# Residual cross-attention over eight batches by nested Winograd block products

A Trainium2 kernel in Tile, and a series of changes to it. Each change is traced through the code, then its result is given.

For each of eight batches the kernel projects queries from `x1` and keys from `x2`, forms scores with keys on the partitions, and takes a softmax over the 1024 keys with the maximum subtracted. The product of `x2` with the exponentials, and then the product of the value weights with that result, are both computed as seven-product Winograd schemes over 2×2 blocks, some of whose products are split the same way once more. TensorE runs the products into PSUM banks `a` and `c` and the `sc` tiles; VectorE and ScalarE form the operand sums, exponentials and evictions; GpSimd does the reductions across partitions and issues the accumulating DMAs. `period` interleaves the end of one batch with the start of the next, and Tile derives the semaphores from the tile accesses in code order, while the `bufs` of each tag decide when a slot is reused.

## The inputs

The reference program's inputs, by name, type and shape:

~~~text
x: float32 [8, 512, 1024]
ctx_2048: float32 [8, 512, 1024]
L0_xattn_Wq: float32 [64, 512]
L0_xattn_bq: float32 [64]
L0_xattn_Wk: float32 [64, 512]
L0_xattn_bk: float32 [64]
L0_xattn_Wv: float32 [512, 512]
L0_xattn_bv: float32 [512]
~~~

## The kernel

This version passes the check below.

~~~python
from contextlib import ExitStack
import concourse.bass as bass
import concourse.tile as tile
from concourse import mybir
from concourse.bass import ts
from concourse.bass_isa import ReduceOp
from concourse._compat import with_exitstack
F32 = mybir.dt.float32
AF = mybir.ActivationFunctionType
ALU = mybir.AluOpType
@with_exitstack
def kernel_body(
    ctx: ExitStack,
    tc: tile.TileContext,
    x1: bass.AP,
    x2: bass.AP,
    x2T: bass.AP,
    wqk: bass.AP,
    bqk: bass.AP,
    wvT: bass.AP,
    bv: bass.AP,
    out: bass.AP,
):
    nc = tc.nc
    P = 128
    B, C, N = x1.shape
    D = wqk.shape[3]
    CT = C // P
    H = 512
    MH = N // P // 2
    WARM = 12
    lo, hi = slice(0, D), slice(D, 2 * D)
    const = ctx.enter_context(tc.tile_pool(name="const", bufs=1))
    sb = ctx.enter_context(tc.tile_pool(name="sb", bufs=1))
    dram = ctx.enter_context(
        tc.tile_pool(name="dram", bufs=2, space=bass.MemoryType.DRAM)
    )
    ps_s = ctx.enter_context(
        tc.tile_pool(name="ps_s", bufs=2, space=bass.MemoryType.PSUM)
    )
    ps_a = ctx.enter_context(
        tc.tile_pool(name="ps_a", bufs=1, space=bass.MemoryType.PSUM)
    )
    wqk_sb = const.tile([P, 2, CT, D], F32, name="wqk_sb")
    bqk_sb = const.tile([P, 2], F32, name="bqk_sb")
    wq_sb, wk_sb = wqk_sb[:, 0], wqk_sb[:, 1]
    bq_sb, bk_sb = bqk_sb[:, 0:1], bqk_sb[:, 1:2]
    bv_sb = const.tile([P, CT], F32, name="bv_sb")
    w = {
        k: const.tile([P, 2, C // 2], F32, name=f"w_{k}")
        for k in ("11", "12", "21", "22", "S1", "S2", "S4")
    }
    def load_values():
        for r in range(2):
            for k in range(2):
                nc.sync.dma_start(w[f"{r + 1}{k + 1}"], wvT[r, k])
    def left_sums(a, *ks):
        for k in ks:
            if k == "S3":
                nc.vector.tensor_tensor(a["21"], a["11"], a["21"], ALU.subtract)
                a["S3"] = a["21"]
            elif k == "S4":
                nc.vector.tensor_tensor(a[k], a["12"], a["S2"], ALU.add)
            else:
                x, y, op = {"S1": ("21", "22", ALU.add), "S2": ("11", "S1", ALU.subtract)}[k]
                nc.vector.tensor_tensor(a[k], a[x], a[y], op)
    def value_sums(*ks):
        for k in ks:
            out, x, y, op = {
                "S1": ("S1", "21", "22", ALU.add),
                "S2": ("S2", "S1", "11", ALU.subtract),
                "S3": ("21", "11", "21", ALU.subtract),
                "S4": ("S4", "12", "S2", ALU.subtract),
            }[k]
            nc.vector.tensor_tensor(w[out], w[x], w[y], op)
        w["S3"] = w["21"]
    class Batch:
        def __init__(self, b):
            self.b = b
            self.a, self.e, self.t, self.y, self.o = {}, {}, {}, {}, {}
            self.mx, self.top, self.den, self.few, self.rden, self.row = {}, {}, {}, {}, {}, {}
            self.tmp, self.bank = {}, {}
            self.inner = {}
    def load_x(s, x):
        s.x = sb.tile([P, CT, N], F32, tag="x", name=f"x_{s.b}_{x.tensor.name}")
        for c in range(CT):
            nc.sync.dma_start(s.x[:, c, :], x[s.b, ts(c, P), :])
    def load_a(s, *ks):
        for k in ks:
            s.a[k] = sb.tile(
                [P, MH, C // 2], F32, tag=f"a{k}", name=f"a{k}_{s.b}", bufs=1 + (k[0] == "2")
            )
            nc.sync.dma_start(s.a[k], x2T[s.b, int(k[0]) - 1, int(k[1]) - 1])
    def sum_a(s, *ks):
        for k in ks:
            if k != "S3":
                s.a[k] = sb.tile([P, MH, C // 2], F32, tag=f"a{k}", name=f"a{k}_{s.b}")
        left_sums(s.a, *ks)
    def begin_s1(s):
        s.a["S1"] = sb.tile([P, MH, C // 2], F32, tag="aS1", name=f"aS1_{s.b}")
        nc.sync.dma_start(s.a["S1"], x2T[s.b, 1, 0])
    def end_s1(s):
        nc.gpsimd.dma_start(s.a["S1"], x2T[s.b, 1, 1], accum_op=ALU.add)
    def negate(s, k):
        if k == "S2":
            s.a[k] = sb.tile([P, MH, C // 2], F32, tag="aS2", name=f"aS2_{s.b}")
        else:
            s.a[k] = s.a["21"]
        nc.scalar.mul(s.a[k], s.a["S1" if k == "S2" else "21"], -1.0)
    def add_11(s, k):
        nc.gpsimd.dma_start(s.a[k], x2T[s.b, 0, 0], accum_op=ALU.add)
    def project(s, nm, w_sb, bank=None):
        if bank:
            ps = ps_a.tile([P, H], F32, tag=bank, name=f"ps_{nm}_{s.b}")
        else:
            ps = ps_s.tile([P, 2, H], F32, tag="sc", name=f"ps_{nm}_{s.b}")[:, 0, :]
        for c in range(CT):
            for h, r in ((0, lo), (1, hi)):
                nc.tensor.matmul(
                    ps[r, :],
                    w_sb[:, c, :],
                    s.x[:, c, ts(h, H)],
                    start=(c == 0),
                    stop=(c == CT - 1),
                )
        return ps
    def queries(s, bank=None):
        ps = project(s, "q", wq_sb, bank)
        s.q = sb.tile([P, N], F32, tag="q", name=f"q_{s.b}", bufs=2)
        def evict():
            halves = ((0, lo, hi), (1, hi, lo))
            for h, r, o in halves:
                nc.scalar.activation(
                    s.q[r, ts(h, H)], ps[r, :], AF.Identity, bias=bq_sb[r, :]
                )
            for h, r, o in halves:
                nc.sync.dma_start(s.q[o, ts(h, H)], s.q[r, ts(h, H)])
        return evict
    def keys(s, bank=None):
        ps = project(s, "k", wk_sb, bank)
        s.k = sb.tile([P, H], F32, tag="k", name=f"k_{s.b}", bufs=2)
        nc.scalar.activation(s.k, ps, AF.Identity, bias=bk_sb)
    def scores(s, h, i, bank=None):
        if i == 0:
            s.e[h] = sb.tile([P, 2, MH, H], F32, tag=f"e{h}", name=f"e_{s.b}_{h}")
        e = s.e[h]
        if bank:
            whole = None
            ps = [
                ps_a.tile([P, H], F32, tag=f"{bank}{g}", name=f"ps_s{bank}{g}_{s.b}_{h}_{i}")
                for g in range(2)
            ]
        else:
            whole = ps_s.tile([P, 2, H], F32, tag="sc", name=f"ps_s_{s.b}_{h}_{i}")
            ps = [whole[:, g, :] for g in range(2)]
        for g, r in ((0, lo), (1, hi)):
            nc.tensor.matmul(
                ps[g], s.k[r, ts(i, P)], s.q[r, ts(h, H)], start=True, stop=True
            )
        def copy(*halves):
            if bank:
                for g in halves or range(2):
                    nc.scalar.copy(e[:, g, i, :], ps[g])
            else:
                nc.scalar.copy(e[:, :, i, :], whole)
        copy.ps = ps
        return copy
    def fold(s, h, i, kind, op):
        e = s.e[h]
        if i == 1:
            s.mx[h] = sb.tile([P, 2, H], F32, tag="fold", name=f"{kind}_{s.b}_{h}", bufs=2)
        f = s.mx[h]
        nc.vector.tensor_tensor(f, e[:, :, 0, :] if i == 1 else f, e[:, :, i, :], op)
    def folds(s, h, kind, op):
        for i in range(1, MH):
            fold(s, h, i, kind, op)
            yield
    def fold_halves(s, h, op):
        f = s.mx[h]
        nc.vector.tensor_tensor(f[:, 0, :], f[:, 0, :], f[:, 1, :], op)
    def highest(s, h, halves=True):
        if halves:
            fold_halves(s, h, ALU.max)
        s.top[h] = sb.tile([P, H], F32, tag="top", name=f"top_{s.b}_{h}", bufs=2)
        nc.gpsimd.partition_all_reduce(s.top[h], s.mx[h][:, 0, :], P, ReduceOp.max)
    def total(s, h):
        fold_halves(s, h, ALU.add)
        s.den[h] = sb.tile([P, H], F32, tag="den", name=f"den_{s.b}_{h}", bufs=2)
        nc.gpsimd.partition_all_reduce(s.den[h], s.mx[h][:, 0, :], P, ReduceOp.add)
        s.few[h] = sb.tile([P, H // P], F32, tag="few", name=f"few_{s.b}_{h}", bufs=2)
        nc.gpsimd.dma_start(
            s.few[h], s.den[h][0:1, :].rearrange("o (p f) -> o p f", p=P)
        )
    def invert(s, h):
        nc.vector.reciprocal(s.few[h], s.few[h])
        s.row[h] = row = dram.tile([1, H], F32, tag="row", name=f"row_{s.b}_{h}")
        nc.gpsimd.dma_start(row.rearrange("o (p f) -> (o p) f", p=P), s.few[h])
    def spread(s, h):
        s.rden[h] = s.den[h]
        nc.gpsimd.dma_start(s.rden[h], s.row[h].broadcast_to([P, H]))
    def shares(s, h):
        invert(s, h)
        spread(s, h)
    def first_exponentials(s, g, i):
        e = s.e[0][:, g, i, :]
        nc.vector.tensor_tensor(e, e, s.top[0], ALU.subtract)
        nc.scalar.activation(e, e, AF.Exp)
    def lower(s, h, i):
        e = s.e[h][:, :, i, :]
        top = s.top[h].unsqueeze(1).to_broadcast([P, 2, H])
        nc.vector.tensor_tensor(e, e, top, ALU.subtract)
    def lowers(s, h, of, to):
        for i in range(of, to):
            lower(s, h, i)
            yield
    def exponential(s, h, i):
        e = s.e[h][:, :, i, :]
        nc.scalar.activation(e, e, AF.Exp)
    def exponentials(s, h, i):
        lower(s, h, i)
        exponential(s, h, i)
    def right_sums(t, k):
        x, y = {"T1": ("12", "11"), "T2": ("T1", "22"), "T3": ("22", "12"), "T4": ("21", "T2")}[k]
        nc.vector.tensor_tensor(t[k], t[x], t[y], ALU.add if k == "T4" else ALU.subtract)
    def open_t(s):
        for n in ("T1", "T2"):
            s.t[n] = sb.tile([P, MH, H], F32, tag=f"e{n}", name=f"e{n}_{s.b}")
        e0, e1 = s.e[0], s.e[1]
        s.t |= {"11": e0[:, 0], "12": e1[:, 0], "21": e0[:, 1], "22": e1[:, 1]}
        s.t["T3"] = s.t["12"]
    def copy_t4(s):
        s.t["T4"] = t4 = sb.tile([P, MH, H], F32, tag="eT4", name=f"eT4_{s.b}")
        for i in (0, 2):
            nc.scalar.copy(t4[:, i : i + 2, :], s.t["21"][:, i : i + 2, :])
    def add_t4(s):
        t4 = s.t["T4"]
        for i in (0, 2):
            nc.gpsimd.dma_start(t4[:, i : i + 2, :], s.t["T2"][:, i : i + 2, :], accum_op=ALU.add)
    def sum_t3(s, i):
        t3 = s.t["T3"][:, i : i + 2, :]
        nc.scalar.mul(t3, t3, -1.0)
        nc.gpsimd.dma_start(t3, s.t["22"][:, i : i + 2, :], accum_op=ALU.add)
    def copy_u1(s, j):
        if j == 0:
            s.tmp[1] = sb.tile([P, 2, H], F32, tag="yT1", name=f"uy1_{s.b}")
        nc.scalar.copy(s.tmp[1][:, j, :], s.bank["a", j])
    def sum_e(s, *ks):
        order = [(k, i) for i in (0, 2) for k in ks]
        for k, i in order if s.b == 0 else sorted(order):
            right_sums({n: v[:, i : i + 2, :] for n, v in s.t.items()}, k)
    def half_sums(s, i, *ks):
        for k in ks:
            right_sums({n: v[:, i : i + 2, :] for n, v in s.t.items()}, k)
    def parts_6(s, k0):
        if k0 == 0:
            for j in range(2):
                s.bank["a", j] = s.bank["a", j]
        for j in range(2):
            ps = s.bank["a", j]
            for k in (k0, k0 + 1):
                nc.tensor.matmul(
                    ps, s.a["S2"][:, k, ts(j, P)], s.t["T2"][:, k, :], start=False, stop=False, skip_group_check=True
                )
            if k0:
                if j == 0:
                    s.tmp[6] = sb.tile([P, 2, H], F32, tag="u6", name=f"uy6_{s.b}")
                nc.scalar.copy(s.tmp[6][:, j, :], ps)
    def keys_parts(s):
        ps = ps_s.tile([P, 2, H], F32, tag="sc", name=f"ps_k_{s.b}")[:, 0, :]
        s.k = sb.tile([P, H], F32, tag="k", name=f"k_{s.b}", bufs=2)
        def add(*tiles):
            for c in tiles:
                for h, r in ((0, lo), (1, hi)):
                    nc.tensor.matmul(
                        ps[r, :], wk_sb[:, c, :], s.x[:, c, ts(h, H)], start=(c == 0), stop=(c == CT - 1)
                    )
            if c == CT - 1:
                nc.scalar.activation(s.k, ps, AF.Identity, bias=bk_sb)
        return add
    def sum_y(s, k):
        y = s.y
        if k == "T2":
            for n in ("T1", "T2", "T4"):
                y[n] = sb.tile([P, 2, H], F32, tag=f"y{n}", name=f"y{n}_{s.b}")
            nc.vector.tensor_tensor(y["T2"], y["11"], y["T3"], ALU.add)
        else:
            nc.vector.tensor_tensor(y[k], y["22" if k == "T1" else "21"], y["T2"], ALU.subtract)
    def iter_t4(s):
        sum_y(s, "T4")
        yield
    HALVES = left, right = slice(0, H // 2), slice(H // 2, H)
    MULT = {
        1: ("11", "11", "a", True),
        2: ("12", "21", "c", True),
        6: ("S2", "T2", "a", False),
        7: ("S3", "T3", "c", True),
        5: ("S1", "T1", "a", False),
        3: ("S4", "22", "a", False),
        4: ("22", "T4", "c", False),
    }
    def o_bank(s, bank):
        return {"a": "c", "c": "a"}.get(bank, bank) if s.b == B - 1 else bank
    def multiply(s, stage, i, left, right, n_k, last=False, hook=None, rows=range(2)):
        ka, kb, bank, opens = MULT[i]
        if stage == "o":
            bank = o_bank(s, bank)
            if i == 2:
                bank, opens = "p", False
        for j in rows:
            if opens:
                s.bank[bank, j] = ps_a.tile(
                    [P, H], F32, tag=f"{bank}{j}", name=f"ps_{stage}{bank}{j}_{s.b}_{i}"
                )
            ps = s.bank[bank, j]
            for n in HALVES if last and j else (slice(0, H),):
                for k in range(n_k):
                    nc.tensor.matmul(
                        ps[:, n],
                        left[ka][:, k, ts(j, P)],
                        right[kb][:, k, n],
                        start=opens and k == 0,
                        stop=i in (2, 3, 4) and k == n_k - 1,
                        skip_group_check=True,
                    )
            if i in (1, 6, 5):
                if j == 0:
                    s.tmp[i] = sb.tile([P, 2, H], F32, tag=f"u{i}", name=f"u{stage}{i}_{s.b}")
                nc.scalar.copy(s.tmp[i][:, j, :], ps)
                if hook and j == 0:
                    hook()
    def multiply_o1(s):
        for j in range(2):
            s.bank["p", j] = ps = ps_s.tile([P, 2, H], F32, tag="sc", name=f"ps_o1{j}_{s.b}")[:, 0, :]
            for k in range(2):
                nc.tensor.matmul(
                    ps, w["11"][:, k, ts(j, P)], s.y["11"][:, k, :], start=k == 0, stop=False, skip_group_check=True
                )
            bank = o_bank(s, "a")
            s.bank[bank, j] = a = ps_a.tile([P, H], F32, tag=f"{bank}{j}", name=f"ps_o{bank}{j}_{s.b}_1")
            nc.scalar.copy(a, ps)
    LEFT = (
        ("S3", "11", "21", ALU.subtract),
        ("S1", "21", "22", ALU.add),
        ("S2", "11", "S1", ALU.subtract),
        ("S4", "12", "S2", ALU.add),
    )
    def weave(*streams):
        streams = list(streams)
        while streams:
            for stream in list(streams):
                if next(stream, "end") == "end":
                    streams.remove(stream)
    def left_stream(s, i, x, tag):
        v = {f"{p + 1}{q + 1}": x[:, ts(q, MH // 2), ts(p, P)] for p in range(2) for q in range(2)}
        sums = sb.tile([P, 4, MH // 2, P], F32, tag=tag, name=f"aI{i}_{s.b}")
        s.inner[i] = v
        for z, (k, x, y, op) in enumerate(LEFT):
            v[k] = sums[:, z]
            nc.vector.tensor_tensor(v[k], v[x], v[y], op)
            yield
    def inner_left(s, i, x, tag):
        weave(left_stream(s, i, x, tag))
    def right_stream(s, i, x, *tags):
        half = x.shape[1] // 2
        v = {f"{q + 1}{r + 1}": x[:, ts(q, half), ts(r, H // 2)] for q in range(2) for r in range(2)}
        last = 4 // len(tags)
        shape = [P, last, half, H // 2]
        sums = [sb.tile(shape, F32, tag=t, name=f"eI{i}{t}_{s.b}") for t in tags]
        both, t2, t4 = sums[0][:, 0:2], sums[-1][:, last - 2], sums[-1][:, last - 1]
        part = x.rearrange("p (q k) (r n) -> p q k r n", q=2, r=2)
        nc.vector.tensor_tensor(
            both, part[:, :, :, 1, :], part[:, 0].rearrange("p k r n -> p r k n"), ALU.subtract
        )
        s.inner[i, "t"] = v | {"T1": both[:, 0], "T3": both[:, 1], "T2": t2, "T4": t4}
        yield
        nc.vector.tensor_tensor(t2, both[:, 0], v["22"], ALU.subtract)
        yield
        nc.vector.tensor_tensor(t4, v["21"], t2, ALU.add)
        yield
    def inner_right(s, i, x, *tags):
        weave(right_stream(s, i, x, *tags))
    def inner_product(s, i, z, ps, opens, *copies):
        ka, kb, _, _ = MULT[z]
        n_k = s.inner[i][ka].shape[1]
        for k in range(n_k):
            nc.tensor.matmul(
                ps,
                s.inner[i][ka][:, k, :],
                s.inner[i, "t"][kb][:, k, :],
                start=opens and k == 0,
                stop=z in (2, 3, 4) and k == n_k - 1,
                skip_group_check=True,
            )
        for copy in copies:
            nc.scalar.copy(copy, ps)
    def inner_parts(s, i):
        ks = ("third", "chain") if i in (2, 7) else ("chain", "third")
        of = {k: ps_s.tile([P, 2, H], F32, tag="sc", name=f"ps_i{i}{k}_{s.b}")[:, 0, left] for k in ks}
        return of["chain"], of["third"]
    def left_values(k):
        x = w[k]
        v = {f"{p + 1}{q + 1}": x[:, q : q + 1, ts(p, P)] for p in range(2) for q in range(2)}
        sums = const.tile([P, 4, 1, P], F32, name=f"w_I{k}")
        for z, (k, x, y, op) in enumerate(LEFT):
            v[k] = sums[:, z]
            nc.vector.tensor_tensor(v[k], v[x], v[y], op)
        return v
    def multiply_57(s):
        s.inner["o7"] = inner_w["o7"]
        on, fresh = o_bank(s, "a"), o_bank(s, "c")
        bank = [ps_a.tile([P, H], F32, tag=f"{fresh}{j}", name=f"ps_o{fresh}{j}_{s.b}_7") for j in range(2)]
        s.bank[fresh, 0], s.bank[fresh, 1] = b0, b1 = bank
        chain, third = inner_parts(s, "o7")
        v = sb.tile([P, 2, H], F32, tag="aI3", name=f"vo7_{s.b}")[:, 0, left]
        s.tmp[5] = sb.tile([P, 2, H], F32, tag="u5", name=f"uo5_{s.b}")
        def plain(i, j, *ks, parts=(slice(0, H),)):
            ps, (ka, kb) = s.bank[on, j], (("S1", "T1"), ("S4", "22"))[i == 3]
            for n in parts:
                for k in ks:
                    nc.tensor.matmul(
                        ps[:, n],
                        w[ka][:, k, ts(j, P)],
                        s.y[kb][:, k, n],
                        start=False,
                        stop=i == 3 and k == 1,
                        skip_group_check=True,
                    )
            if i == 5 and 1 in ks:
                nc.scalar.copy(s.tmp[5][:, j, :], ps)
        plain(5, 0, 0, 1)
        inner_product(s, "o7", 1, chain, True, b0[:, left])
        inner_product(s, "o7", 7, third, True, v)
        plain(5, 1, 0)
        inner_product(s, "o7", 6, chain, False, b1[:, left])
        inner_product(s, "o7", 2, b0[:, left], False)
        plain(5, 1, 1)
        inner_product(s, "o7", 5, chain, False, b0[:, right])
        inner_product(s, "o7", 4, b1[:, left], False)
        nc.scalar.copy(b1[:, right], chain)
        plain(3, 0, 0)
        inner_product(s, "o7", 3, b0[:, right], False)
        plain(3, 0, 1)
        if s.b < B - 1:
            plain(3, 1, 0, 1)
        def rest():
            plain(3, 1, 0, 1, parts=HALVES)
        def complete():
            b = b1.rearrange("p (a n) -> p a n", a=2)
            nc.vector.tensor_tensor(b, b, v.unsqueeze(1).to_broadcast([P, 2, H // 2]), ALU.add)
        return complete, rest
    def multiply_seeded(s, i, v_tag, hooks={}, bank=None):
        bank = bank or MULT[i][2]
        def fresh(j):
            s.bank[bank, j] = ps = ps_a.tile(
                [P, H], F32, tag=f"{bank}{j}", name=f"ps_y{bank}{j}_{s.b}_{i}"
            )
            return ps
        b0 = fresh(0)
        chain, third = inner_parts(s, i)
        v = sb.tile([P, 2, H], F32, tag=v_tag, name=f"v{i}_{s.b}")[:, 0, left]
        def step(z, ps, opens, out=None, of=None):
            inner_product(s, i, z, ps, opens)
            if out is not None:
                nc.scalar.copy(out, of)
            if z in hooks:
                hooks[z]()
        step(1, chain, True, b0[:, left], chain)
        step(7, third, True, v, third)
        b1 = fresh(1)
        step(6, chain, False, b1[:, left], chain)
        step(2, b0[:, left], False)
        step(5, chain, False, b0[:, right], chain)
        step(4, b1[:, left], False, b1[:, right], chain)
        step(3, b0[:, right], False)
        def complete():
            b = b1.rearrange("p (a n) -> p a n", a=2)
            nc.vector.tensor_tensor(b, b, v.unsqueeze(1).to_broadcast([P, 2, H // 2]), ALU.add)
        return complete
    def join_67(s):
        nc.vector.tensor_tensor(s.tmp[6], s.tmp[6], s.tmp[7], ALU.add)
    def copy_7(s, j):
        if j == 0:
            s.tmp[7] = sb.tile([P, 2, H], F32, tag="u1", name=f"uy7_{s.b}")
        nc.scalar.copy(s.tmp[7][:, j, :], s.bank["c", j])
    def evict_t3(s):
        s.y["T3"] = y = sb.tile([P, 2, H], F32, tag="y12", name=f"yT3_{s.b}")
        for j in range(2):
            nc.vector.tensor_tensor(
                y[:, j, :], s.tmp[7][:, j, :], s.bank["c", j], ALU.subtract
            )
    def scale_y(s, *ks):
        for k in ks:
            rden = s.rden[k in ("T3", "22")].unsqueeze(1).to_broadcast([P, 2, H])
            nc.vector.tensor_tensor(s.y[k], s.y[k], rden, ALU.mult)
    RESULT = {"11": ("c", 1), "22": ("c", 5), "12": ("a", None), "21": ("c", 6)}
    def evict_y(s, k):
        bank, add = RESULT[k]
        if k == "22" or s.b == B - 1 and k == "21":
            bank, add = "a", 6
        s.y[k] = y = sb.tile([P, 2, H], F32, tag=f"y{k}", name=f"y{k}_{s.b}")
        for j in range(2):
            nc.vector.tensor_tensor(y[:, j, :], s.bank[bank, j], s.tmp[add][:, j, :], ALU.add)
    def block(s, k, x):
        r, h = int(k[0]) - 1, int(k[1]) - 1
        return x[s.b, 2 * r * P : 2 * (r + 1) * P, ts(h, H)].rearrange("(t p) n -> p t n", p=P)
    def add_x1(s, k):
        nc.gpsimd.dma_start(s.tmp[RESULT[k][1]], block(s, k, x1), accum_op=ALU.add)
    def evict_o(s, k):
        bank, add = RESULT[k] if k != "11" else ("p", None)
        bank = o_bank(s, bank)
        r, h = int(k[0]) - 1, int(k[1]) - 1
        def bias(j):
            return bv_sb[:, 2 * r + j : 2 * r + j + 1]
        if s.b == B - 1 and k == "11":
            o = s.x[:, 0:2, ts(h, H)]
            for j in range(2):
                nc.vector.scalar_tensor_tensor(
                    o[:, j, :], s.bank[bank, j], bias(j), o[:, j, :], ALU.add, ALU.add
                )
                nc.sync.dma_start(out[s.b, ts(j, P), ts(h, H)], o[:, j, :])
            return
        if s.b == B - 1 and add is None:
            for j, n, engine in (
                (0, slice(0, H), nc.sync), (1, left, nc.scalar), (1, right, nc.sync)
            ):
                o = s.x[:, 2 * r + j, ts(h, H)][:, n]
                nc.vector.scalar_tensor_tensor(
                    o, s.bank[bank, j][:, n], bias(j), o, ALU.add, ALU.add
                )
                engine.dma_start(out[s.b, ts(2 * r + j, P), ts(h, H)][:, n], o)
            return
        if s.b == B - 1:
            o = s.x[:, 2 * r : 2 * r + 2, ts(h, H)]
            for j in range(2):
                nc.vector.scalar_tensor_tensor(
                    o[:, j, :], s.bank[bank, j], bias(j), o[:, j, :], ALU.add, ALU.add
                )
            for j in range(2):
                nc.vector.tensor_tensor(o[:, j, :], o[:, j, :], s.tmp[add][:, j, :], ALU.add)
                nc.sync.dma_start(out[s.b, ts(2 * r + j, P), ts(h, H)], o[:, j, :])
            return
        if add is None:
            o = sb.tile([P, 2, H], F32, tag="u1" if k == "11" else "r", name=f"r{k}_{s.b}")
            for j in range(2):
                nc.scalar.activation(o[:, j, :], s.bank[bank, j], AF.Identity, bias=bias(j))
        else:
            u = s.tmp[add]
            o = sb.tile([P, 2, H], F32, tag="y12", name=f"o{k}_{s.b}") if k == "21" else u
            for j in range(2):
                nc.vector.scalar_tensor_tensor(
                    o[:, j, :], s.bank[bank, j], bias(j), u[:, j, :], ALU.add, ALU.add
                )
        if k != "21":
            nc.gpsimd.dma_start(o, block(s, k, x1), accum_op=ALU.add)
        nc.sync.dma_start(block(s, k, out), o)
    def add_tile(s, h, i):
        nc.gpsimd.dma_start(s.mx[h], s.e[h][:, :, i, :], accum_op=ALU.add)
    def copy_first(s, h):
        s.mx[h] = sb.tile([P, 2, H], F32, tag="fold", name=f"sum_{s.b}_{h}", bufs=2)
        nc.scalar.copy(s.mx[h], s.e[h][:, :, 0, :])
    def sums(s, h):
        for i in range(1, MH):
            fold(s, h, i, "sum", ALU.add)
        total(s, h)
    def head_queries(s, x_sb, h, bank=None):
        if bank:
            ps = ps_a.tile([P, H], F32, tag=bank, name=f"ps_q_{s.b}_{h}")
        else:
            ps = ps_s.tile([P, 2, H], F32, tag="sc", name=f"ps_q_{s.b}_{h}")[:, 0, :]
        def add(*tiles):
            for c in tiles:
                for r in (lo, hi):
                    nc.tensor.matmul(
                        ps[r, :], wq_sb[:, c, :], x_sb[:, c, ts(h, H)], start=(c == 0), stop=(c == CT - 1)
                    )
            if c == CT - 1:
                nc.scalar.activation(s.q[:, ts(h, H)], ps, AF.Identity, bias=bq_sb)
        return add
    def head_keys(s, n, bank):
        ps = ps_a.tile([P, H], F32, tag=bank, name=f"ps_k{bank}_{s.b}")
        def add(*tiles):
            for c in tiles:
                for h, r in ((0, lo), (1, hi)):
                    nc.tensor.matmul(
                        ps[r, n], wk_sb[:, c, :], s.x[:, c, ts(h, H)][:, n], start=(c == 0), stop=(c == CT - 1)
                    )
            if c == CT - 1:
                nc.scalar.activation(s.k[:, n], ps[:, n], AF.Identity, bias=bk_sb)
        return add
    def head(s):
        s.q = sb.tile([P, N], F32, tag="q", name=f"q_{s.b}", bufs=2)
        s.k = sb.tile([P, H], F32, tag="k", name=f"k_{s.b}", bufs=2)
        x1_sb = sb.tile([P, CT, N], F32, tag="x", name="x1_head")
        x2_sb = sb.tile([P, 2, MH, H], F32, tag="e1", name="x2_head")
        s.x = x2_sb.rearrange("p a (b t) n -> p (a b) (t n)", t=2)
        def load_x1(c, h):
            nc.sync.dma_start(
                x1_sb[:, c : c + 2, ts(h, H)],
                x1[s.b, c * P : (c + 2) * P, ts(h, H)].rearrange("(t p) n -> p t n", p=P),
            )
        nc.gpsimd.dma_start(bqk_sb, bqk)
        nc.gpsimd.dma_start(bv_sb, bv)
        nc.scalar.dma_start(wqk_sb, wqk)
        warm = const.tile([P, P], F32, name="warm")
        nc.vector.memset(warm, 0.0)
        ps = ps_a.tile([P, H], F32, tag="a0", name="ps_warm")
        for _ in range(WARM):
            nc.tensor.matmul(ps[:, 0:P], warm, warm, start=True, stop=True)
        load_x1(0, 0)
        load_x1(2, 0)
        for n in HALVES:
            for c in range(CT):
                to, of = (
                    x.rearrange("p (h n) -> p h n", h=2)[:, :, n]
                    for x in (s.x[:, c, :], x2[s.b, ts(c, P), :])
                )
                nc.sync.dma_start(to, of)
        nc.scalar.activation(warm[:, 0:1], warm[:, 0:1], AF.Exp)
        load_x1(0, 1)
        load_x1(2, 1)
        load_a(s, "21", "22", "11", "12")
        load_values()
        tiles = range(CT)
        head_queries(s, x1_sb, 0, "c1")(*tiles)
        head_keys(s, left, "c0")(*tiles)
        more_keys = head_keys(s, right, "a0")
        more_keys(0)
        s.mx[0] = f = sb.tile([P, 2, H], F32, tag="fold", name=f"max_{s.b}_0", bufs=2)
        copies = [scores(s, 0, i) for i in range(2)]
        for g in range(2):
            nc.scalar.copy(s.e[0][:, g, 0, :], copies[0].ps[g])
            nc.vector.tensor_tensor(f[:, g, :], s.e[0][:, g, 0, :], copies[1].ps[g], ALU.max)
        fold_halves(s, 0, ALU.max)
        more_keys(*tiles[1:])
        copies[1]()
        more_queries = head_queries(s, x1_sb, 1)
        more_queries(0)
        for i, bank in ((2, "a"), (3, "c")):
            copy = scores(s, 0, i, bank)
            for g in range(2):
                nc.vector.tensor_tensor(f[:, 0, :], f[:, 0, :], copy.ps[g], ALU.max)
            copy()
        highest(s, 0, halves=False)
        sum_a(s, "S1", "S2")
        more_queries(*tiles[1:])
        load_x(states[1], x1)
        copies = [scores(s, 1, 0), scores(s, 1, 1), scores(s, 1, 2, "c")]
        for g in range(2):
            for i in range(MH):
                first_exponentials(s, g, i)
        for copy in copies:
            copy()
        fold(s, 0, 1, "sum", ALU.add)
        fold(s, 0, 2, "sum", ALU.add)
        fold(s, 1, 1, "max", ALU.max)
    def head_second(s, n):
        scores(s, 1, 3)()
        fold(s, 1, 2, "max", ALU.max)
        value_sums("S1", "S2")
        fold(s, 1, 3, "max", ALU.max)
        queries(n)()
        load_x(n, x2)
        highest(s, 1)
        weave(left_stream(s, 5, s.a["S1"], "i2"))
        for i in range(MH - 1):
            exponentials(s, 1, i)
    def scores_and(n, h, i_bank, bank, project):
        for i in range(MH):
            scores(n, h, i, bank if i == i_bank else None)()
        return project()
    def nothing():
        pass
    def period(s, n, nn, nnn):
        late = s.b >= 1
        five = late and nn is not None
        def first(i, rows=range(2)):
            multiply(s, "y", i, s.a, s.t, MH, rows=rows)
        def second(i):
            if i == 1:
                multiply_o1(s)
            else:
                multiply(s, "o", i, w, s.y, 2, n is None and i == 3)
        def next_queries():
            evict = queries(nn, "c0")
            load_x(nn, x2)
            if five:
                return evict
            evict()
        def next_keys():
            keys(nn)
            if nnn:
                load_x(nnn, x1)
        def scores_0():
            then = scores_and(n, 0, 1 if nn else 2, "c", next_queries if nn else nothing)
            if nn is None:
                first(6, (1,))
            if s.b:
                for i in range(1, MH):
                    fold(n, 0, i, "max", ALU.max)
                highest(n, 0)
            return then
        def add_exponential(i):
            exponential(n, 0, i)
            add_tile(n, 0, i)
        def first_sum():
            copy_first(n, 0)
            add_tile(n, 0, 1)
        open_t(s)
        if s.b == 0:
            multiply(s, "y", 1, s.a, s.t, MH, hook=lambda: negate(s, "S3"))
            add_11(s, "S3")
            head_second(s, n)
            half_sums(s, 0, "T1", "T2")
            exponentials(s, 1, MH - 1)
            fold(s, 0, 3, "sum", ALU.add)
            s.a["S4"] = sb.tile([P, MH, C // 2], F32, tag="aS4", name=f"aS4_{s.b}")
            nc.scalar.copy(s.a["S4"], s.a["S2"])
            nc.gpsimd.dma_start(s.a["S4"], x2T[s.b, 0, 1], accum_op=ALU.add)
            copy_t4(s)
            half_sums(s, 2, "T1", "T2")
            load_a(n, "11")
            first(2)
            total(s, 0)
            evict_y(s, "11")
            more_keys = keys_parts(n)
            more_keys(0, 1)
            parts_6(s, 0)
            more_keys(2, 3)
            load_x(nn, x1)
            parts_6(s, 2)
            for i in range(1, MH):
                fold(s, 1, i, "sum", ALU.add)
            total(s, 1)
            sum_e(s, "T3")
            weave(right_stream(s, 5, s.t["T1"], "y21", "u5"))
            add_t4(s)
            load_a(n, "21", "22")
            scores_0()
            shares(s, 0)
            weave(left_stream(s, 7, s.a["S3"], "yT4"), right_stream(s, 7, s.t["T3"], "yT1", "yT2"))
            complete_5 = multiply_seeded(s, 5, "r")
            weave(left_stream(s, 3, s.a["S4"], "aI3"), right_stream(s, 3, s.t["22"], "eT1"))
            complete_5()
            complete_7 = multiply_seeded(s, 7, "y12")
            fold(n, 0, 1, "max", ALU.max)
            fold(n, 0, 2, "max", ALU.max)
            complete_7()
            copy_7(s, 0)
            fold(n, 0, 3, "max", ALU.max)
            highest(n, 0)
            shares(s, 1)
            complete_3 = multiply_seeded(s, 3, "r", {7: lambda: copy_7(s, 1)}, "c")
            join_67(s)
            evict_y(s, "22")
            lower(n, 0, 0)
            lower(n, 0, 1)
            complete_3()
            evict_t3(s)
            weave(left_stream(s, 4, s.a["22"], "a12"), right_stream(s, 4, s.t["T4"], "eT2"))
            scale_y(s, "11", "T3", "22")
        else:
            complete_1 = multiply_seeded(s, 1, "y11")
            sum_e(s, "T1", "T2")
            complete_1()
            sums_5 = left_stream(s, 5, s.a["S1"], "i2"), right_stream(s, 5, s.t["T1"], "y21", "u1")
            if n:
                weave(folds(s, 1, "sum", ALU.add), left_stream(s, 7, s.a["S3"], "yT4"))
                total(s, 1)
                invert(s, 0)
            else:
                weave(folds(s, 1, "sum", ALU.add), left_stream(s, 7, s.a["S3"], "yT4"))
                weave(*sums_5)
            complete_2 = multiply_seeded(
                s, 2, "y22", {5: lambda: copy_u1(s, 0), 4: lambda: copy_u1(s, 1)}
            )
            sum_t3(s, 0)
            sum_t3(s, 2)
            if n is None:
                total(s, 1)
            complete_2()
            evict_y(s, "11")
            copy_t4(s)
            add_t4(s)
            first(6, (0,) if n and nn is None else range(2))
            if n:
                weave(*sums_5)
            if n:
                sum_a(s, "S4")
                evict_q = scores_0()
                spread(s, 0)
                shares(s, 1)
            if n:
                weave(right_stream(s, 7, s.t["T3"], "yT1", "yT2"), left_stream(s, 3, s.a["S4"], "aI3"))
            else:
                sum_a(s, "S4")
                weave(right_stream(s, 7, s.t["T3"], "yT1", "yT2"), left_stream(s, 3, s.a["S4"], "aI3"))
                invert(s, 0)
                spread(s, 0)
            complete_5 = multiply_seeded(
                s, 5, "r", {6: evict_q} if five else {}, "a"
            )
            complete_5()
            if n is None:
                shares(s, 1)
            if n:
                weave(right_stream(s, 3, s.t["22"], "eT1"), lowers(n, 0, 0, 1))
            else:
                inner_right(s, 3, s.t["22"], "eT1")
            complete_7 = multiply_seeded(s, 7, "y12")
            complete_7()
            hooks = {7: lambda: copy_7(s, 1)}
            if n:
                hooks |= {6: lambda: exponential(n, 0, 0), 4: lambda: exponential(n, 0, 1)}
            copy_7(s, 0)
            if n:
                lower(n, 0, 1)
            complete_3 = multiply_seeded(s, 3, "r", hooks, "c")
            if n is None:
                inner_left(s, 4, s.a["22"], "a12")
            join_67(s)
            evict_y(s, "22")
            if n is None:
                inner_right(s, 4, s.t["T4"], "eT2")
            if n:
                for i in range(2, MH):
                    lower(n, 0, i)
            complete_3()
            evict_t3(s)
        if n:
            if s.b:
                load_a(n, "11")
            begin_s1(n)
            if nn is None:
                load_x(n, x1)
            if nn:
                scores_and(n, 1, 2, "a", nothing)
            else:
                scores(n, 1, 0)()
                scores(n, 1, 1)()
                third = scores(n, 1, 2, "a")
                third(0)
                scores(n, 1, 3)()
                third(1)
            if s.b == 0:
                exponential(n, 0, 0)
            elif nn:
                first_sum()
            end_s1(n)
            if nn:
                next_keys()
        if late and n:
            weave(left_stream(s, 4, s.a["22"], "a12"), right_stream(s, 4, s.t["T4"], "eT2"))
        if late:
            scale_y(s, "11", "T3", "22")
        sum_y(s, "T2")
        if s.b == 0:
            sum_y(s, "T1")
        if five:
            weave(folds(n, 1, "max", ALU.max))
        hooks = {}
        if s.b == 0:
            hooks = {6: lambda: exponential(n, 0, 1), 4: lambda: copy_first(n, 0)}
        elif n:
            hooks = {6: lambda: add_exponential(2), 5: lambda: exponential(n, 0, 3)}
            if nn is None:
                hooks[7] = first_sum
        complete_4 = multiply_seeded(s, 4, "r", hooks, "c" if n else "a")
        if five:
            highest(n, 1)
        complete_4()
        if late and n:
            negate(n, "S3")
        if n:
            load_a(n, "12")
        if nn:
            load_a(nn, "21", "22")
        evict_y(s, "21")
        if n is None:
            sum_y(s, "T1")
        if five:
            add_tile(n, 0, 3)
            add_11(n, "S3")
        scale_y(s, "21")
        if s.b == 0:
            add_tile(n, 0, 1)
            sum_y(s, "T4")
        if late and n:
            sum_y(s, "T1")
        if five:
            weave(iter_t4(s), right_stream(s, "o7", s.y["T3"], "eT1"))
        elif s.b:
            sum_y(s, "T4")
        if n is None:
            inner_right(s, "o7", s.y["T3"], "eT1")
        if late and n and not five:
            weave(folds(n, 1, "max", ALU.max), right_stream(s, "o7", s.y["T3"], "eT1"))
            highest(n, 1)
            add_11(n, "S3")
        second(1)
        if s.b == 0:
            exponentials(n, 0, 2)
            exponentials(n, 0, 3)
            add_tile(n, 0, 2)
            weave(folds(n, 1, "max", ALU.max))
            highest(n, 1)
            value_sums("S3", "S4")
            inner_w["o7"] = left_values("21")
        second(6)
        if n:
            add_x1(s, "21")
        if s.b == 0:
            negate(n, "S3")
            add_11(n, "S3")
        if s.b == 0:
            lower(n, 1, 0)
            lower(n, 1, 1)
        second(2)
        evict_o(s, "11")
        if n:
            if not five:
                add_tile(n, 0, 3)
            if late:
                inner_left(n, 1, n.a["11"], "i2")
        if late:
            complete_7, rest = multiply_57(s)
        else:
            second(5)
        if s.b == 0:
            exponential(n, 1, 0)
            exponential(n, 1, 1)
        if n:
            for i in range(MH) if s.b else (2,):
                exponentials(n, 1, i)
        if late:
            complete_7()
        else:
            second(7)
        if n:
            negate(n, "S2")
            add_11(n, "S2")
        evict_o(s, "22")
        if s.b == 0:
            exponentials(n, 1, 3)
            inner_left(n, 1, n.a["11"], "i2")
        if n:
            weave(
                right_stream(n, 1, n.e[0][:, 0], "yT1", "yT2"), left_stream(n, 2, n.a["12"], "aS4")
            )
            inner_right(n, 2, n.e[0][:, 1], "eT4")
            if s.b == 0:
                second(3)
            evict_o(s, "12")
            second(4)
            total(n, 0)
            evict_o(s, "21")
        else:
            second(4)
            evict_o(s, "21")
            rest()
            evict_o(s, "12")
    inner_w = {}
    states = [Batch(b) for b in range(B)] + [None, None, None]
    with tc.manual_schedule():
        head(states[0])
        for b in range(B):
            period(*states[b : b + 4])
_OUT = (8, 512, 1024)
def kernel(x, ctx_2048, L0_xattn_Wq, L0_xattn_bq, L0_xattn_Wk, L0_xattn_bk, L0_xattn_Wv, L0_xattn_bv):
    import numpy as _np
    import concourse.bacc as _bacc
    import concourse.tile as _tile
    from concourse.bass_utils import run_bass_kernel_spmd as _run
    laid = {
        "x1": _np.asarray(x),
        "x2": _np.asarray(ctx_2048),
        "x2T": _np.asarray(ctx_2048).reshape(8, 2, 256, 2, 4, 128).transpose(0, 1, 3, 5, 4, 2),
        "wqk": _np.stack([_np.asarray(L0_xattn_Wq), _np.asarray(L0_xattn_Wk)]).reshape(2, 64, 4, 128).transpose(3, 0, 2, 1),
        "bqk": _np.stack([_np.asarray(L0_xattn_bq), _np.asarray(L0_xattn_bk)] * 2).reshape(2, 2, 64).transpose(0, 2, 1).reshape(128, 2),
        "wvT": _np.asarray(L0_xattn_Wv).reshape(2, 256, 2, 2, 128).transpose(0, 2, 4, 3, 1),
        "bv": _np.asarray(L0_xattn_bv).reshape(-1, 128).T,
    }
    nc = _bacc.Bacc("TRN2", target_bir_lowering=False, num_devices=1)
    arrays, args = {}, []
    for name, a in laid.items():
        a = _np.ascontiguousarray(a)
        arrays[f"in_{name}_dram"] = a
        args.append(nc.dram_tensor(f"in_{name}_dram", a.shape, mybir.dt.from_np(a.dtype), kind="ExternalInput").ap())
    args.append(nc.dram_tensor("out_0_dram", _OUT, F32, kind="ExternalOutput").ap())
    with _tile.TileContext(nc) as tc:
        kernel_body(tc, *args)
    r = _run(nc, [arrays], core_ids=[0])
    return r.results[0]["out_0_dram"]
~~~

## The check

Each version is built for the chip and then run in the instruction-level simulator with its race detector on. The run must end, and the outputs must be finite and agree with the reference within bounds. A version can fail by a data race (a PSUM bank conflict among them), a semaphore race, a deadlock, NaN or inf, wrong values, a read of memory that it has not written, or a refusal by the build. The simulator fills memory that was never written with NaN and refuses most reads of bytes that still belong to an earlier tile. Tile gives a tile its slot at its first write; tiles of one tag take their slots in the order in which the code first writes them, while other ready work may be reordered; a deadlock over slots is found when the kernel is built.

## Change 1, to the kernel above

~~~diff
--- before.py
+++ after.py
@@ -60,10 +60,10 @@
                 nc.vector.tensor_tensor(a["21"], a["11"], a["21"], ALU.subtract)
                 a["S3"] = a["21"]
             elif k == "S4":
-                nc.vector.tensor_tensor(a[k], a["12"], a["S2"], ALU.add)
+                nc.vector.tensor_tensor(a[k], a["12"], a["S2"], ALU.subtract)
             else:
-                x, y, op = {"S1": ("21", "22", ALU.add), "S2": ("11", "S1", ALU.subtract)}[k]
-                nc.vector.tensor_tensor(a[k], a[x], a[y], op)
+                x, y = {"S1": ("21", "22"), "S2": ("11", "S1")}[k]
+                nc.vector.tensor_tensor(a[k], a[x], a[y], ALU.subtract)
     def value_sums(*ks):
         for k in ks:
             out, x, y, op = {
@@ -98,9 +98,9 @@
         left_sums(s.a, *ks)
     def begin_s1(s):
         s.a["S1"] = sb.tile([P, MH, C // 2], F32, tag="aS1", name=f"aS1_{s.b}")
-        nc.sync.dma_start(s.a["S1"], x2T[s.b, 1, 0])
+        nc.scalar.mul(s.a["S1"], s.a["22"], -1.0)
     def end_s1(s):
-        nc.gpsimd.dma_start(s.a["S1"], x2T[s.b, 1, 1], accum_op=ALU.add)
+        nc.gpsimd.dma_start(s.a["S1"], x2T[s.b, 1, 0], accum_op=ALU.add)
     def negate(s, k):
         if k == "S2":
             s.a[k] = sb.tile([P, MH, C // 2], F32, tag="aS2", name=f"aS2_{s.b}")
@@ -185,6 +185,13 @@
         nc.gpsimd.partition_all_reduce(s.top[h], s.mx[h][:, 0, :], P, ReduceOp.max)
     def total(s, h):
         fold_halves(s, h, ALU.add)
+        spread_total(s, h)
+    def total_1(s):
+        t = s.t["T3"]
+        s.mx[1] = sb.tile([P, 2, H], F32, tag="fold", name=f"sum_{s.b}_1", bufs=2)
+        nc.vector.tensor_tensor(s.mx[1], t[:, 0:2, :], t[:, 2:4, :], ALU.add)
+        total(s, 1)
+    def spread_total(s, h):
         s.den[h] = sb.tile([P, H], F32, tag="den", name=f"den_{s.b}_{h}", bufs=2)
         nc.gpsimd.partition_all_reduce(s.den[h], s.mx[h][:, 0, :], P, ReduceOp.add)
         s.few[h] = sb.tile([P, H // P], F32, tag="few", name=f"few_{s.b}_{h}", bufs=2)
@@ -220,8 +227,8 @@
         lower(s, h, i)
         exponential(s, h, i)
     def right_sums(t, k):
-        x, y = {"T1": ("12", "11"), "T2": ("T1", "22"), "T3": ("22", "12"), "T4": ("21", "T2")}[k]
-        nc.vector.tensor_tensor(t[k], t[x], t[y], ALU.add if k == "T4" else ALU.subtract)
+        x, y = {"T1": ("12", "11"), "T2": ("T1", "22"), "T3": ("22", "12")}[k]
+        nc.vector.tensor_tensor(t[k], t[x], t[y], ALU.subtract if k == "T1" else ALU.add)
     def open_t(s):
         for n in ("T1", "T2"):
             s.t[n] = sb.tile([P, MH, H], F32, tag=f"e{n}", name=f"e{n}_{s.b}")
@@ -231,14 +238,13 @@
     def copy_t4(s):
         s.t["T4"] = t4 = sb.tile([P, MH, H], F32, tag="eT4", name=f"eT4_{s.b}")
         for i in (0, 2):
-            nc.scalar.copy(t4[:, i : i + 2, :], s.t["21"][:, i : i + 2, :])
+            nc.scalar.mul(t4[:, i : i + 2, :], s.t["21"][:, i : i + 2, :], -1.0)
     def add_t4(s):
         t4 = s.t["T4"]
         for i in (0, 2):
             nc.gpsimd.dma_start(t4[:, i : i + 2, :], s.t["T2"][:, i : i + 2, :], accum_op=ALU.add)
     def sum_t3(s, i):
         t3 = s.t["T3"][:, i : i + 2, :]
-        nc.scalar.mul(t3, t3, -1.0)
         nc.gpsimd.dma_start(t3, s.t["22"][:, i : i + 2, :], accum_op=ALU.add)
     def copy_u1(s, j):
         if j == 0:
@@ -481,7 +487,7 @@
     def copy_7(s, j):
         if j == 0:
             s.tmp[7] = sb.tile([P, 2, H], F32, tag="u1", name=f"uy7_{s.b}")
-        nc.scalar.copy(s.tmp[7][:, j, :], s.bank["c", j])
+        nc.scalar.mul(s.tmp[7][:, j, :], s.bank["c", j], -1.0)
     def evict_t3(s):
         s.y["T3"] = y = sb.tile([P, 2, H], F32, tag="y12", name=f"yT3_{s.b}")
         for j in range(2):
@@ -499,7 +505,10 @@
             bank, add = "a", 6
         s.y[k] = y = sb.tile([P, 2, H], F32, tag=f"y{k}", name=f"y{k}_{s.b}")
         for j in range(2):
-            nc.vector.tensor_tensor(y[:, j, :], s.bank[bank, j], s.tmp[add][:, j, :], ALU.add)
+            if k == "21":
+                nc.vector.tensor_tensor(y[:, j, :], s.tmp[add][:, j, :], s.bank[bank, j], ALU.subtract)
+            else:
+                nc.vector.tensor_tensor(y[:, j, :], s.bank[bank, j], s.tmp[add][:, j, :], ALU.add)
     def block(s, k, x):
         r, h = int(k[0]) - 1, int(k[1]) - 1
         return x[s.b, 2 * r * P : 2 * (r + 1) * P, ts(h, H)].rearrange("(t p) n -> p t n", p=P)
@@ -714,10 +723,12 @@
             exponentials(s, 1, MH - 1)
             fold(s, 0, 3, "sum", ALU.add)
             s.a["S4"] = sb.tile([P, MH, C // 2], F32, tag="aS4", name=f"aS4_{s.b}")
-            nc.scalar.copy(s.a["S4"], s.a["S2"])
+            nc.scalar.mul(s.a["S4"], s.a["S2"], -1.0)
             nc.gpsimd.dma_start(s.a["S4"], x2T[s.b, 0, 1], accum_op=ALU.add)
             copy_t4(s)
             half_sums(s, 2, "T1", "T2")
+            sum_t3(s, 0)
+            sum_t3(s, 2)
             load_a(n, "11")
             first(2)
             total(s, 0)
@@ -728,10 +739,7 @@
             more_keys(2, 3)
             load_x(nn, x1)
             parts_6(s, 2)
-            for i in range(1, MH):
-                fold(s, 1, i, "sum", ALU.add)
-            total(s, 1)
-            sum_e(s, "T3")
+            total_1(s)
             weave(right_stream(s, 5, s.t["T1"], "y21", "u5"))
             add_t4(s)
             load_a(n, "21", "22")
~~~

The change flips signs in the outer product's operands `S1`, `S2`, `S4`, `T2`, `T3` and `T4`, compensates in `copy_7` and `evict_y`, and takes batch 0's second denominator from `T3` through `total_1`. Two things are to be checked: whether the signs of products 3, 4, 5, 6 and 7 agree with every eviction, and whether `T3` holds each of batch 0's exponentials once when `total_1` reads it.

`left_sums` makes S1 = 21 − 22 in batch 0; later, `begin_s1` negates the already loaded `22` tile and `end_s1` adds block 21. By either route S2 = 11 − S1 and S4 = 12 − S2. On the right T1 = 12 − 11, T2 = T1 + 22, T3 = 12 + 22 and T4 = T2 − 21. `tmp[6]` holds P1 + P6, and `join_67` adds −P7 from `copy_7`. Adding P5 gives a21·b12 + a22·b22, the `22` result; subtracting P4 gives a21·b11 + a22·b21, the `21` result. `evict_t3` forms −P7 − P3, which expands to result 22 minus result 12.

`s.t["T3"]` is the storage of `s.t["12"]`, `s.e[1][:, 0]`. Batch 0's `sum_t3` calls follow its last exponentials and both `half_sums`, and add `s.e[1][:, 1]` once; `sum_e(s, "T3")` is gone. `total_1` reads the tile those DMAs wrote, so it waits for them. Its add, `fold_halves` and the reduction cover 2 × 4 × 128 = 1024 exponentials, each once. Later batches finish their folds before `sum_t3`.

Verdict: it passes the check.

Result: the version passed the check.

## Change 2, on top of change 1

~~~diff
--- before.py
+++ after.py
@@ -771,20 +771,20 @@
             sum_e(s, "T1", "T2")
             complete_1()
             sums_5 = left_stream(s, 5, s.a["S1"], "i2"), right_stream(s, 5, s.t["T1"], "y21", "u1")
+            sum_t3(s, 0)
+            sum_t3(s, 2)
             if n:
-                weave(folds(s, 1, "sum", ALU.add), left_stream(s, 7, s.a["S3"], "yT4"))
-                total(s, 1)
+                weave(left_stream(s, 7, s.a["S3"], "yT4"))
+                total_1(s)
                 invert(s, 0)
             else:
-                weave(folds(s, 1, "sum", ALU.add), left_stream(s, 7, s.a["S3"], "yT4"))
+                weave(left_stream(s, 7, s.a["S3"], "yT4"))
                 weave(*sums_5)
             complete_2 = multiply_seeded(
                 s, 2, "y22", {5: lambda: copy_u1(s, 0), 4: lambda: copy_u1(s, 1)}
             )
-            sum_t3(s, 0)
-            sum_t3(s, 2)
             if n is None:
-                total(s, 1)
+                total_1(s)
             complete_2()
             evict_y(s, "11")
             copy_t4(s)
~~~

The change moves both `sum_t3` calls of the later batches ahead of product 2 and replaces the folds over `s.e[1]` with `total_1`. Two things are to be checked: whether every reader of the original `s.t["12"]` precedes the in-place sum, and whether the `fold` tile first written in `total_1` gets a slot in an order that cannot deadlock.

`s.t["T3"]` aliases `s.t["12"]`, the tile half `s.e[1][:, 0]`. Its original contents enter T1 through `sum_e(s, "T1", "T2")`, which stands before the moved calls; the folds over `s.e[1]`, the other reader, are gone. Products 1 and 2 read `s.e[0]`, product 3 reads `s.e[1][:, 1]`, and `right_stream(s, 5, s.t["T1"], ...)` reads T1. The accumulating DMAs wait for T1's reads, and `total_1` and product 7 wait for the DMAs. T3 is 12 + 22, so adding tiles 0–1 to 2–3, `fold_halves` and the reduction count 2 × 4 × 128 = 1024 exponentials once.

Tag `fold` has two slots. Before `total_1` its last two tiles are the batch's half-0 sum and half-1 maximum, read for the last time by `total(n, 0)` and `highest(n, 1)` in the preceding period. Neither release needs anything after `total_1`. The next `fold` write, the maximum in `scores_0`, still follows it; when `n` is None there is none. Every wait points backwards in the code, so no circle can close.

Verdict: it passes the check.

Result: the version passed the check.

## Change 3, on top of change 2

~~~diff
--- before.py
+++ after.py
@@ -739,7 +739,10 @@
             more_keys(2, 3)
             load_x(nn, x1)
             parts_6(s, 2)
-            total_1(s)
+            for i in range(1, MH):
+                fold(s, 1, i, "sum", ALU.add)
+            total(s, 1)
+            sum_e(s, "T3")
             weave(right_stream(s, 5, s.t["T1"], "y21", "u5"))
             add_t4(s)
             load_a(n, "21", "22")
~~~

The change replaces batch 0's `total_1(s)` with folds over `s.e[1]`, `total(s, 1)` and `sum_e(s, "T3")`. Two things are to be checked: whether `s.e[1]` still holds the separate exponentials when the folds read it, so that `s.den[1]` counts each once, and whether `s.t["T3"]` equals the sum of blocks `12` and `22` when product 7 reads it.

Batch 0 still calls `sum_t3(s, 0)` and `sum_t3(s, 2)` right after `half_sums(s, 2, "T1", "T2")`. Their DMAs add `s.e[1][:, 1]` into `s.e[1][:, 0]`, so when the folds read, half 0 holds 12 + 22 and half 1 holds 22. The folds wait for those DMAs, and `fold_halves` adds the two halves: `s.den[1]` sums 12 once and 22 twice. This fault comes first in the code, but `rden[1]` scales only `T3` and `22`, hence columns 512 to 1023.

`sum_e(s, "T3")` calls `right_sums`, which in the version it starts from adds `22` to `12`. `s.t["12"]` is the storage of `s.t["T3"]` and already holds 12 + 22, so T3 becomes 12 + 2·22. Product 7 gains S3·b22, `copy_7` negates it, and `join_67` puts it into `s.tmp[6]`.

`evict_y(s, "21")` starts from `s.tmp[6]`, so result 21 is off by −S3·b22. The second stage multiplies it by w12 and w22, which makes columns 0 to 511 of batch 0 wrong as well.

Verdict: it gives wrong values.

Result: the version gave wrong values.

~~~text
output 0 (8, 512, 1024): relative error 4.686e-02 (under 2e-2 is asked for); farthest at (0, 490, 249): 1.9187177419662476 for -0.5753869414329529
~~~
